# A change to a kernel

A Trainium2 kernel in Tile for eight cores. Each change is traced through the code before it is run; then its result is given, and at the end why.

## The reference

~~~python
import numpy as np
import jax
import jax.numpy as jnp
def _softmax(x, axis=-1):
    return jax.nn.softmax(x, axis=axis)
def _gelu(x):
    return jax.nn.gelu(x, approximate=True)
def _silu(x):
    return jax.nn.silu(x)
def _sigmoid(x):
    return jax.nn.sigmoid(x)
def _layernorm(x, axis=-1, eps=1e-05):
    m = jnp.mean(x, axis=axis, keepdims=True)
    v = jnp.var(x, axis=axis, keepdims=True)
    return (x - m) / jnp.sqrt(v + eps)
def _scatter_add(tgt, idx, src, axis=0):
    return tgt.at[idx].add(src)
def _segment_sum(src, seg, n):
    return jax.ops.segment_sum(src, seg, n)
kernel_name = 'mk_seq_postln_d1_jaxref_r8_a663a2'
def setup_float32(seed: int=0):
    np.random.seed(seed)
    _w = jnp.asarray
    def _L0_attn_setup():
        import jax, jax.numpy as jnp
        import numpy as np
        BATCH, SEQ, EMBED = (8, 128, 256)
        HEADS, LATENT = (16, 64)
        HEAD_DIM = EMBED // HEADS
        NOPE = HEAD_DIM // 4
        ROPE_D = HEAD_DIM - NOPE
        THETA = 10000.0
        def _rope_tables(seq_len):
            freqs = 1.0 / THETA ** (jnp.arange(0, ROPE_D, 2, dtype=jnp.float32) / ROPE_D)
            emb = jnp.arange(seq_len, dtype=jnp.float32)[:, None] * freqs[None, :]
            return (jnp.cos(emb), jnp.sin(emb))
        def _apply_rope(x, cos, sin):
            xe, xo = (x[..., ::2], x[..., 1::2])
            return jnp.concatenate([xe * cos - xo * sin, xo * cos + xe * sin], axis=-1)
        key = jax.random.key(0)
        ks = jax.random.split(key, 5)
        x = jax.random.normal(ks[0], (BATCH, SEQ, EMBED), jnp.float32)
        Wq = jax.random.normal(ks[1], (EMBED, EMBED), jnp.float32) * 0.02
        Wkv_down = jax.random.normal(ks[2], (EMBED, LATENT), jnp.float32) * 0.02
        Wk_up = jax.random.normal(ks[3], (LATENT, EMBED), jnp.float32) * 0.02
        Wv_up = jax.random.normal(ks[4], (LATENT, EMBED), jnp.float32) * 0.02
        return {'x': x, 'Wq': Wq, 'Wkv_down': Wkv_down, 'Wk_up': Wk_up, 'Wv_up': Wv_up}
    _L0_attn_in = _L0_attn_setup()
    def _L0_ffn_setup():
        import jax, jax.numpy as jnp
        import numpy as np
        DIM = 256
        INTER = 176
        N_EXPERTS = 16
        TOP_K = 2
        N_SHARED = 2
        SHARED_INTER = N_SHARED * INTER
        def _swiglu(t, wa, wb, wo):
            h = jax.nn.silu(t @ wa.T) * (t @ wb.T)
            return h @ wo.T
        key = jax.random.key(0)
        ks = jax.random.split(key, 9)
        s = 0.02
        return {'x': jax.random.normal(ks[0], (4, 256, DIM), dtype=jnp.float32), 'gate_w': jax.random.normal(ks[1], (N_EXPERTS, DIM), dtype=jnp.float32) * s, 'w1': jax.random.normal(ks[2], (N_EXPERTS, INTER, DIM), dtype=jnp.float32) * s, 'w2': jax.random.normal(ks[3], (N_EXPERTS, DIM, INTER), dtype=jnp.float32) * s, 'w3': jax.random.normal(ks[4], (N_EXPERTS, INTER, DIM), dtype=jnp.float32) * s, 'sw1': jax.random.normal(ks[5], (SHARED_INTER, DIM), dtype=jnp.float32) * s, 'sw2': jax.random.normal(ks[6], (DIM, SHARED_INTER), dtype=jnp.float32) * s, 'sw3': jax.random.normal(ks[7], (SHARED_INTER, DIM), dtype=jnp.float32) * s}
    _L0_ffn_in = _L0_ffn_setup()
    _d = {'L0_attn_x': _L0_attn_in['x'], 'L0_attn_Wq': _L0_attn_in['Wq'], 'L0_attn_Wkv_down': _L0_attn_in['Wkv_down'], 'L0_attn_Wk_up': _L0_attn_in['Wk_up'], 'L0_attn_Wv_up': _L0_attn_in['Wv_up'], 'L0_ffn_gate_w': _L0_ffn_in['gate_w'], 'L0_ffn_w1': _L0_ffn_in['w1'], 'L0_ffn_w2': _L0_ffn_in['w2'], 'L0_ffn_w3': _L0_ffn_in['w3'], 'L0_ffn_sw1': _L0_ffn_in['sw1'], 'L0_ffn_sw2': _L0_ffn_in['sw2'], 'L0_ffn_sw3': _L0_ffn_in['sw3']}
    _x0 = _d['L0_attn_x']
    _d['L0_attn_x'] = jax.random.normal(jax.random.fold_in(jax.random.key(0), 1), (1, 2048, 256), dtype=_x0.dtype)
    del _x0
    return _d
def reference_float32(L0_attn_x, L0_attn_Wq, L0_attn_Wkv_down, L0_attn_Wk_up, L0_attn_Wv_up, L0_ffn_gate_w, L0_ffn_w1, L0_ffn_w2, L0_ffn_w3, L0_ffn_sw1, L0_ffn_sw2, L0_ffn_sw3):
    def _L0_attn_ref(x, Wq, Wkv_down, Wk_up, Wv_up):
        import jax, jax.numpy as jnp
        import numpy as np
        BATCH, SEQ, EMBED = (8, 128, 256)
        HEADS, LATENT = (16, 64)
        HEAD_DIM = EMBED // HEADS
        NOPE = HEAD_DIM // 4
        ROPE_D = HEAD_DIM - NOPE
        THETA = 10000.0
        def _rope_tables(seq_len):
            freqs = 1.0 / THETA ** (jnp.arange(0, ROPE_D, 2, dtype=jnp.float32) / ROPE_D)
            emb = jnp.arange(seq_len, dtype=jnp.float32)[:, None] * freqs[None, :]
            return (jnp.cos(emb), jnp.sin(emb))
        def _apply_rope(x, cos, sin):
            xe, xo = (x[..., ::2], x[..., 1::2])
            return jnp.concatenate([xe * cos - xo * sin, xo * cos + xe * sin], axis=-1)
        B, S, E = x.shape
        q = (x @ Wq).reshape(B, S, HEADS, HEAD_DIM).transpose(0, 2, 1, 3)
        q_nope, q_rope = (q[..., :NOPE], q[..., NOPE:])
        c_kv = x @ Wkv_down
        k = (c_kv @ Wk_up).reshape(B, S, HEADS, HEAD_DIM).transpose(0, 2, 1, 3)
        v = (c_kv @ Wv_up).reshape(B, S, HEADS, HEAD_DIM).transpose(0, 2, 1, 3)
        k_nope, k_rope = (k[..., :NOPE], k[..., NOPE:])
        cos, sin = _rope_tables(S)
        q_rope = _apply_rope(q_rope, cos, sin)
        k_rope = _apply_rope(k_rope, cos, sin)
        qf = jnp.concatenate([q_nope, q_rope], axis=-1)
        kf = jnp.concatenate([k_nope, k_rope], axis=-1)
        scale = jnp.float32(1.0 / np.sqrt(HEAD_DIM))
        scores = jnp.einsum('bhqd,bhkd->bhqk', qf, kf) * scale
        causal = jnp.triu(jnp.ones((S, S), dtype=bool), k=1)
        scores = jnp.where(causal, -jnp.inf, scores)
        weights = jax.nn.softmax(scores, axis=-1)
        out = jnp.einsum('bhqk,bhkd->bhqd', weights, v)
        return out.transpose(0, 2, 1, 3).reshape(B, S, E)
    def _L0_ffn_ref(x, gate_w, w1, w2, w3, sw1, sw2, sw3):
        import jax, jax.numpy as jnp
        import numpy as np
        DIM = 256
        INTER = 176
        N_EXPERTS = 16
        TOP_K = 2
        N_SHARED = 2
        SHARED_INTER = N_SHARED * INTER
        def _swiglu(t, wa, wb, wo):
            h = jax.nn.silu(t @ wa.T) * (t @ wb.T)
            return h @ wo.T
        shape = x.shape
        t = x.reshape(-1, DIM)
        scores = jax.nn.softmax(t @ gate_w.T, axis=-1)
        weights, indices = jax.lax.top_k(scores, TOP_K)
        y = jnp.zeros_like(t)
        for e in range(N_EXPERTS):
            w_e = jnp.sum(jnp.where(indices == e, weights, 0.0), axis=-1)
            y = y + _swiglu(t, w1[e], w3[e], w2[e]) * w_e[:, None]
        z = _swiglu(t, sw1, sw3, sw2)
        return (y + z).reshape(shape)
    x = L0_attn_x
    x = _layernorm(x + _L0_attn_ref(x, L0_attn_Wq, L0_attn_Wkv_down, L0_attn_Wk_up, L0_attn_Wv_up), axis=-1)
    x = _layernorm(x + _L0_ffn_ref(x, L0_ffn_gate_w, L0_ffn_w1, L0_ffn_w2, L0_ffn_w3, L0_ffn_sw1, L0_ffn_sw2, L0_ffn_sw3), axis=-1)
    return x
_drawn_inputs = setup_float32
def setup_float32(seed=0):
    import zlib
    import numpy as np
    out = dict(_drawn_inputs(seed))
    spreads = {}
    factors = {'L0_attn_Wq': 8.0,
     'L0_attn_Wkv_down': 8.0,
     'L0_attn_Wk_up': 8.0,
     'L0_attn_Wv_up': 8.0,
     'L0_ffn_gate_w': 8.0,
     'L0_ffn_w1': 8.0,
     'L0_ffn_w2': 8.0,
     'L0_ffn_w3': 8.0,
     'L0_ffn_sw1': 2.893,
     'L0_ffn_sw2': 2.868,
     'L0_ffn_sw3': 2.863}
    for name, (base, spread) in spreads.items():
        noise = np.random.default_rng([zlib.crc32(name.encode()), seed]).standard_normal(out[name].shape)
        drawn = base * np.exp(spread * noise) if base else spread * noise
        out[name] = jnp.asarray(drawn.astype(out[name].dtype))
    for name, factor in factors.items():
        out[name] = (out[name] * factor).astype(out[name].dtype)
    return out
def setup_inputs():
    return {k: jnp.asarray(v).astype(jnp.bfloat16) for k, v in setup_float32(0).items()}
def reference(**inputs):
    out = reference_float32(**{k: v.astype(jnp.float32) for k, v in inputs.items()})
    return jax.tree.map(lambda v: v.astype(jnp.bfloat16), out)
~~~

## The kernel

This version passes the check below. Parts that the changes do not touch are left out, as marked.

~~~python
import numpy as np
import ml_dtypes
import concourse.bass as bass
import concourse.tile as tile
from concourse import mybir
BF = mybir.dt.bfloat16
F32 = mybir.dt.float32
FR = mybir.dt.float32r
U32 = mybir.dt.uint32
ACT = mybir.ActivationFunctionType
ALU = mybir.AluOpType
ALL = [list(range(8))]
AXES = ("core_a", "core_b", "hbm")
SHIFT = 80.0
def input_shard_spec():
    return {
        "L0_attn_Wq": (None, AXES),
        "L0_attn_Wk_up": (None, AXES),
        "L0_attn_Wv_up": (None, AXES),
        "L0_ffn_w1": (AXES, None, None),
        "L0_ffn_w2": (AXES, None, None),
        "L0_ffn_w3": (AXES, None, None),
        "L0_ffn_sw1": (AXES, None),
        "L0_ffn_sw2": (None, AXES),
        "L0_ffn_sw3": (AXES, None),
    }
def _rope_table():
    freqs = 1.0 / 10000.0 ** (np.arange(0, 12, 2, dtype=np.float32) / 12)
    emb = np.arange(2048, dtype=np.float32)[:, None] * freqs[None, :].astype(np.float32)
    c, s = np.cos(emb), np.sin(emb)
    t = np.zeros((2048, 32), np.float32)
    t[:, :4] = 1.0
    t[:, 4:16:2] = c
    t[:, 5:16:2] = c
    t[:, 18:24] = -s
    t[:, 26:32] = s
    return np.ascontiguousarray(t.reshape(16, 128, 32).transpose(1, 0, 2))
L_MIN = 1e-25
L_MAX = 1e25
def _selectors():
    e = np.zeros((3, 8, 128), np.int64)
    for r in range(8):
        e[0, r], e[1, r] = r, 8 + r
        e[2, r, 0:48], e[2, r, 48:96], e[2, r, 96:128] = r, 8 + r, 16
    e = e.reshape(-1)
    return (e[None, :] == np.arange(17)[:, None]).astype(ml_dtypes.bfloat16)
def kernel(tc, ins, outs):
# ... lines 48 to 53 left out
    g_dram = [nc.dram_tensor(f"g_dram{i}", [16, n], BF) for i, n in enumerate((128, 64))]
# ... lines 55 to 63 left out
    ):
        xT = cp.tile([128, 2, 2048], BF, name="xT")
        wd = cp.tile([128, 2, 64], BF, name="wd")
        nc.sync.dma_start(out=wd[:], in_=ins["L0_attn_Wkv_down"].rearrange("(h p) l -> p h l", p=128))
        wu = cp.tile([64, 64], BF, name="wu")
        nc.scalar.dma_start(out=wu[:, 0:32], in_=ins["L0_attn_Wk_up"][:, :])
        nc.scalar.dma_start(out=wu[:, 32:64], in_=ins["L0_attn_Wv_up"][:, :])
        wall = cp.tile([128, 2, 96], BF, name="wall")
        wlo = cp.tile([128, 2, 64], BF, name="wlo")
        nc.sync.dma_start_transpose(out=xT[:, :, 0:512], in_=xf[0:512, :])
        nc.scalar.dma_start(out=wall[:, :, 0:32], in_=ins["L0_attn_Wq"].rearrange("(h p) c -> p h c", p=128))
        rope = cp.tile([128, 16, 32], F32, name="rope")
# ... lines 76 to 81 left out
        for nm, snm in (("w1", "sw1"), ("w3", "sw3")):
            t = cp.tile([128, 3, 256], BF, name=nm + "n")
            tl = cp.tile([12, 256], BF, name=nm + "l")
# ... lines 85 to 92 left out
        w2n = cp.tile([128, 2, 396], BF, name="w2n")
# ... lines 94 to 98 left out
        gw = cp.tile([16, 256], BF, name="gw")
        nc.sync.dma_start(out=gw[:], in_=ins["L0_ffn_gate_w"][:, :])
        pid = nc.sync.partition_id()
        xo = [cp.tile([n, 256], BF, name=f"xo{i}") for i, n in enumerate((128, 64, 64))]
# ... lines 103 to 105 left out
        sel = cp.tile([17, 3072], BF, name="sel")
        nc.sync.dma_start(out=sel[:], in_=sel_d[:, :])
        idb = cp.tile([128, 128], BF, name="idb")
        idf = cp.tile([128, 128], F32, name="idf")
        nc.gpsimd.memset(idb[:], 1.0)
        nc.gpsimd.affine_select(idb[:], idb[:], pattern=[[-1, 128]], compare_op=ALU.is_equal, fill=0.0, base=0, channel_multiplier=1)
        qk = cp.tile([128, 16, 4, 64], BF, name="qk")
# ... lines 113 to 115 left out
        va = cp.tile([128, 16, 98], FR, name="va")
        vz = cp.tile([128, 49], F32, name="vz")
# ... lines 118 to 122 left out
        iota = cp.tile([128, 16], F32, name="iota")
        nc.gpsimd.iota(iota[:], pattern=[[1, 16]], base=0, channel_multiplier=0, allow_small_or_imprecise_dtypes=True)
        dummy = cp.tile([128, 1], F32, name="dummy")
        mhalf = cp.tile([128, 1], F32, name="mhalf")
        nc.gpsimd.memset(mhalf[:], -0.5)
        gt = cp.tile([17, 64], BF, name="gt")
        gb = [cp.tile([128, 3, 8, n], BF, name=f"gb{i}") for i, n in enumerate((128, 64))]
        for i in range(2):
            nc.gpsimd.memset(gb[i][96:128, 2], 0.5)
        floor = cp.tile([49, 1], F32, name="floor")
        nc.gpsimd.tensor_tensor(floor[:], idf[0:49, 16:17], idf[0:49, 48:49], ALU.add)
        nc.gpsimd.tensor_scalar(floor[:], floor[:], 1e-30, None, ALU.mult)
        okc = cp.tile([128, 3], F32, name="okc")
        nc.gpsimd.memset(okc[:], 0.0)
        ones = cp.tile([128, 16], F32, name="ones")
        nc.gpsimd.memset(ones[:], 1.0)
        wz = cp.tile([128, 512], BF, name="wz")
        nc.vector.memset(wz[:], 0.0)
        def warm(count, cols=512):
            wps = ps_y.tile([128, 512], F32, name="wps", tag="y")
            for _ in range(count):
                nc.tensor.matmul(wps[:, 0:cols], wz[:, 0:128], wz[:, 0:cols], start=True, stop=True)
        def fold_weights():
            warm(5)
            pd = ps_m.tile([64, 256], BF, name="pd", tag="m")
# ... lines 148 to 150 left out
            wdT = cp.tile([64, 256], BF, name="wdT")
            nc.vector.tensor_copy(wdT[:], pd[:])
            pf = ps_m.tile([128, 2, 64], F32, name="pf", tag="m")
# ... lines 154 to 158 left out
        pending = []
        def flush():
            todo = pending[:]
            pending.clear()
            for fn in todo:
                fn()
        qT = cp.tile([128, 2048], BF, name="qT")
        kT = cp.tile([128, 2048], BF, name="kT")
        def qkv(j):
            js = slice(4 * j, 4 * j + 4)
            pq = ps_m.tile([128, 4, 96], F32, name="pq", tag="m")
            for i in range(4):
                for h in range(2):
                    xt = xT[:, h, 512 * j + 128 * i:512 * j + 128 * i + 128]
                    nc.tensor.matmul(pq[:, i, :], xt, wall[:, h, :], start=h == 0, stop=False)
                    nc.tensor.matmul(pq[:, i, 32:96], xt, wlo[:, h, :], start=False, stop=h == 1)
            nc.scalar.copy(va[:, js, :].rearrange("p t (h c) -> p t h c", h=2)[:, :, :, 0:16], pq[:, :, 64:96].rearrange("p t (h c) -> p t h c", h=2))
            pending.append(lambda: rotate(j, pq))
        def rotate(j, pq):
            js = slice(4 * j, 4 * j + 4)
            src = pq[:, :, 0:64].rearrange("p t (h c) -> p t h c", h=4)
            a = wp.tile([128, 4, 4, 16], F32, name="ra")
            b = wp.tile([128, 4, 4, 16], F32, name="rb")
# ... lines 182 to 192 left out
        def qk_turn(j):
            pr = ps_m.tile([128, 2, 512], BF, name="pr", tag="m")
            for s in (1, 0):
                for i in range(4):
                    nc.tensor.transpose(pr[:, s, 128 * i:128 * i + 128], qk[:, 4 * j + i, 2 * s:2 * s + 2].rearrange("p h c -> p (h c)"), idb[:])
            def evac():
                nc.vector.tensor_copy(kT[:, 512 * j:512 * j + 512], pr[:, 1, :])
                (nc.scalar.copy if j == 0 else nc.vector.tensor_copy)(qT[:, 512 * j:512 * j + 512], pr[:, 0, :])
            pending.append(evac)
        o_send = [cp.tile([n, 8, 34], F32, name=f"o_send{i}") for i, n in enumerate((128, 64, 64))]
        o_recv = [cp.tile([n, 8, 34], F32, name=f"o_recv{i}") for i, n in enumerate((128, 64, 64))]
        class Block:
            def __init__(self, j):
                self.j = j
                self.groups = [[(4 * j + 1, 0, 384, 128), (4 * j + 3, 384, 128, 384)], [(4 * j + 2, 0, 256, 256)]]
                self.groups += [[(kb, 0, 512, 0)] for kb in range(4 * j, -1, -1)]
                self.count = [0, 0]
                self.total = 2 * (4 * j + 4)
                self.po = None
            def scores(self, g):
                j = self.j
                width = sum(s[2] for s in g)
                s_ps = [ps_s.tile([128, 512], F32, name="s_ps", tag="s") for _ in range(2)]
# ... lines 216 to 224 left out
                for h in range(2):
                    p_sb = ppool.tile([128, 512], FR, name="p_sb", tag="p")
# ... lines 227 to 232 left out
            def values(self, g, ps):
                if self.po is None:
                    self.po = [ps_o.tile([49, 512], F32, name="po", tag="o") for _ in range(2)]
# ... lines 236 to 246 left out
            def evacuate(self):
                self.oa = wp.tile([49, 512], F32, name="oa")
                parts = [slice(0, 256), slice(256, 512)] if self.j == 3 else [slice(0, 512)]
                for c in parts:
                    nc.scalar.activation(self.oa[:, c], self.po[0][:, c], ACT.Identity, bias=floor[:])
                def join(c):
                    nc.vector.tensor_tensor(self.oa[:, c], self.oa[:, c], self.po[1][:, c], ALU.add)
                for c in parts:
                    pending.append(lambda c=c: join(c))
            def turn(self):
                j = self.j
                n = 128 if j < 2 else 64
                m = 512 // n
                ot = ps_m.tile([n, m, 64], F32, name="ot", tag="m")
                for i in range(m):
                    nc.tensor.transpose(ot[:, i, 0:49], self.oa[:, n * i:n * i + n], idf[0:49, 0:49])
                dst = o_send[max(j - 1, 0)][:, (4 * j if j < 2 else 0):(4 * j + 4 if j < 2 else 8), :].rearrange("p s (h c) -> p s h c", h=2)
                src = ot[:].rearrange("p s (h c) -> p s h c", h=2)[:, :, :, 0:17]
                pending.append(lambda: nc.vector.tensor_copy(dst, src))
        def exchange(i):
            with tc.collective(replica_groups=ALL, shared_outs=[o_recv[i][:]], sems=1) as cc:
                (recv,) = cc.sems
                blocks[i + 1].turn()
                flush()
                inc = cc.remote_dma_broadcast_einops(o_recv[i][:], o_send[i][:], remote_sem=recv, rearrange="R p S f -> S p R f")
                cc.wait_inc(recv, inc, acquire=[o_recv[i][:]])
        s13 = cp.tile([128, 2, 2, 396], BF, name="s13")
        s2 = cp.tile([128, 3, 256], BF, name="s2")
        s2l = cp.tile([12, 256], BF, name="s2l")
        w13 = cp.tile([128, 8, 2, 2, 396], BF, name="w13")
        w2T = cp.tile([128, 8, 3, 256], BF, name="w2T")
        w2L = cp.tile([96, 256], BF, name="w2L")
        gT = cp.tile([128, 2, 16], BF, name="gT")
        w13L = cp.tile([128, 2, 2, 8, 12], BF, name="w13L")
        def turn_w13(k):
            t, tl = nat[("w1", "w3")[k]]
            pw = ps_m.tile([128, 2, 512], BF, name="pw", tag="m")
            for h in range(2):
                for c in range(3):
                    nc.tensor.transpose(pw[:, h, 128 * c:128 * c + 128], t[:, c, 128 * h:128 * h + 128], idb[:])
                nc.tensor.transpose(pw[:, h, 384:396], tl[:, 128 * h:128 * h + 128], idb[0:12, 0:12])
            pending.append(lambda: nc.scalar.copy(s13[:, k], pw[:, :, 0:396]))
        def turn_w2():
            pw = ps_m.tile([128, 4, 256], BF, name="pw2", tag="m")
            for h in range(2):
                for c in range(3):
                    nc.tensor.transpose(pw[:, c, 128 * h:128 * h + 128], w2n[:, h, 128 * c:128 * c + 128], idb[:])
                nc.tensor.transpose(pw[0:12, 3, 128 * h:128 * h + 128], w2n[:, h, 384:396], idb[:])
            pending.append(lambda: nc.vector.tensor_copy(s2[:], pw[:, 0:3, :]))
            pending.append(lambda: nc.vector.tensor_copy(s2l[:], pw[0:12, 3, :]))
        def gather_w2():
            pg = ps_m.tile([128, 2, 16], BF, name="pg", tag="m")
            for h in range(2):
                nc.tensor.transpose(pg[:, h, :], gw[:, 128 * h:128 * h + 128], idb[0:16, 0:16])
            nc.vector.tensor_copy(gT[:], pg[:])
            with tc.collective(replica_groups=ALL, shared_outs=[w2T[:], w2L[:]], sems=1) as cc:
                (recv,) = cc.sems
                inc = cc.remote_dma_broadcast_einops(w2T[:].rearrange("p r c d -> p r (c d)"), s2[:].rearrange("p c d -> p (c d)"), remote_sem=recv, repeat="R p f -> S p R f")
                inc += cc.remote_dma_broadcast_einops(w2L[:], s2l[:], remote_sem=recv, repeat="R p f -> S (R p) f")
                cc.wait_inc(recv, inc, acquire=[w2T[:], w2L[:]])
        def gather_w13():
            with tc.collective(replica_groups=ALL, shared_outs=[w13[:]], sems=1) as cc:
                (recv,) = cc.sems
                inc = cc.remote_dma_broadcast_einops(w13[:].rearrange("p r a h c -> p r (a h c)"), s13[:].rearrange("p a h c -> p (a h c)"), remote_sem=recv, repeat="R p f -> S p R f")
                cc.wait_inc(recv, inc, acquire=[w13[:]])
        def leftover_w13():
            nc.gpsimd.tensor_copy(w13L[:], w13[:, :, :, :, 384:396].rearrange("p r k h c -> p k h r c"))
        def layernorm(dst, src, n, later=False):
            st = wp.tile([128, 6], F32, name="st")
            nc.vector.bn_stats(st[0:n], src)
            mv = wp.tile([128, 2], F32, name="mv")
            nc.vector.bn_aggr(mv[0:n], st[0:n])
            ve = wp.tile([128, 1], F32, name="ve")
            nc.vector.tensor_scalar(ve[0:n], mv[0:n, 1:2], 1e-5, None, ALU.add)
            rs = wp.tile([128, 1], F32, name="rs")
            nc.gpsimd.tensor_tensor(rs[0:n], ve[0:n], mhalf[0:n], ALU.pow)
            fin = lambda: nc.vector.tensor_scalar(dst, src, mv[0:n, 0:1], rs[0:n], ALU.subtract, ALU.mult)
            pending.append(fin) if later else fin()
        def w13c(k, c, h):
            return w13[:, c % 8, k, h, 128 * (c // 8):128 * (c // 8) + 128] if c < 24 else w13L[:, k, h].rearrange("p r c -> p (r c)")
        class Piece:
            def __init__(self, i):
                self.i, self.n = i, (128, 64, 64)[i]
                n = self.n
                self.base = (0, 1024, 1536)[i]
                self.x1 = cp.tile([n, 256], F32, name=f"x1_{i}")
                self.xh = cp.tile([128, 2, n], BF, name=f"xh_{i}")
                self.hT = cp.tile([128, 25, n], BF, name=f"hT_{i}")
                self.fs = cp.tile([n, 256], BF, name=f"fs_{i}")
                self.fr = cp.tile([n, 8, 256], BF, name=f"fr_{i}")
                self.xl = cp.tile([128, 2, n], BF, name=f"xl_{i}")
                self.y = None
            def norm(self):
                n, i = self.n, self.i
                o = o_recv[i][:].rearrange("p r (h c) -> p r h c", h=2)
                xr = wp.tile([n, 256], F32, name=f"xr{i}", bufs=1)
                rl = wp.tile([n, 8, 2, 1], F32, name=f"rl{i}", bufs=1)
                nc.vector.reciprocal(rl[:], o[:, :, :, 16:17])
                nc.vector.tensor_tensor(xr[:].rearrange("p (r h c) -> p r h c", r=8, h=2), o[:, :, :, 0:16], rl[:].broadcast_to([n, 8, 2, 16]), ALU.mult)
                nc.vector.tensor_tensor(xr[:], xr[:], xo[i][:], ALU.add)
                layernorm(self.x1[:], xr[:], n, True)
            def count(self):
                n, i = self.n, self.i
                l = o_recv[i][:].rearrange("p r (h c) -> p (r h) c", h=2)[:, :, 16]
                ge = wp.tile([n, 16], F32, name="ge", bufs=1)
                nc.vector.tensor_scalar(ge[:], l, L_MIN, None, ALU.is_ge)
                nc.vector.scalar_tensor_tensor(ge[:], l, L_MAX, ge[:], ALU.is_le, ALU.mult, accum_out=okc[0:n, i:i + 1])
            def turn(self):
                n = self.n
                px = ps_m.tile([128, 2, 128], F32, name="px", tag="m")
                for h in range(2):
                    nc.tensor.transpose(px[:, h, 0:n], self.x1[:, 128 * h:128 * h + 128], idf[0:n, 0:n])
                def evac():
                    nc.vector.tensor_copy(self.xh[:], px[:, :, 0:n])
                    nc.vector.tensor_tensor(self.xl[:], px[:, :, 0:n], self.xh[:], ALU.subtract)
                pending.append(evac)
            def gate(self):
                n, i = self.n, self.i
                pl = ps_m.tile([n, 16], F32, name="pl", tag="m")
                k = 0
                for t in (self.xh, self.xl):
                    for h in range(2):
                        nc.tensor.matmul(pl[:], t[:, h, :], gT[:, h, :], start=k == 0, stop=k == 3)
                        k += 1
                pending.extend(self.pick(pl))
            def pick(self, pl):
                n, i = self.n, self.i
                m8 = wp.tile([n, 8], F32, name=f"m8{i}", bufs=1)
                self.nm = wp.tile([n, 1], F32, name=f"nm{i}", bufs=1)
                self.eg = wp.tile([n, 16], F32, name=f"eg{i}", bufs=1)
                self.se = wp.tile([n, 1], F32, name=f"se{i}", bufs=1)
                self.mk = wp.tile([n, 16], F32, name=f"mk{i}", bufs=1)
                i8 = wp.tile([n, 8], U32, name=f"i8{i}", bufs=1)
                fi = wp.tile([n, 2], F32, name=f"fi{i}", bufs=1)
                lg = wp.tile([n, 16], F32, name=f"lg{i}", bufs=1)
                self.lg = lg
                mk = self.mk
                return [
                    lambda: nc.vector.tensor_copy(lg[:], pl[:]),
                    lambda: nc.vector.max(m8[:], lg[:]),
                    lambda: nc.vector.tensor_scalar(self.nm[:], m8[:, 0:1], -1.0, None, ALU.mult),
                    lambda: nc.vector.max_index(i8[:], m8[:], lg[:]),
# ... lines 389 to 392 left out
            def gate_exp(self):
                nc.scalar.activation(self.eg[:], self.lg[:], ACT.Exp, bias=self.nm[:], accum_out=self.se[:])
            def gates(self):
                n, i = self.n, self.i
                re = wp.tile([n, 1], F32, name=f"re{i}", bufs=1)
                nc.vector.reciprocal(re[:], self.se[:])
                nc.vector.tensor_scalar(self.mk[:], self.mk[:], re[:], 0.5, ALU.mult, ALU.mult)
                self.g = wp.tile([n, 17], BF, name=f"g{i}", bufs=1)
                nc.vector.memset(self.g[:, 16:17], 0.5)
                nc.vector.tensor_tensor(self.g[:, 0:16].rearrange("p (w r) -> p r w", w=2), self.eg[:].rearrange("p (r w) -> p r w", w=2), self.mk[:].rearrange("p (r w) -> p r w", w=2), ALU.mult)
            def gate_turn(self):
                n, i = self.n, self.i
                pgt = ps_m.tile([17, n], BF, name="pgt", tag="m")
                nc.tensor.transpose(pgt[:], self.g[:], idb[0:n, 0:n])
                pending.append(lambda: nc.vector.tensor_copy(gt[:], pgt[:]) if i == 2 else self.spread(pgt))
            def spread(self, pgt):
                n, i = self.n, self.i
                gs = wp.tile([16, n], BF, name=f"gs{i}", bufs=1)
                nc.vector.tensor_copy(gs[:], pgt[0:16, :])
                nc.sync.dma_start(out=g_dram[i][:, :], in_=gs[:])
                gd = g_dram[i][:, :].rearrange("(w r) t -> w r t", w=2)
                nc.sync.dma_start(out=gb[i][:, 0:2], in_=gd.unsqueeze(0).broadcast_to([128, 2, 8, n]))
                for w in range(2):
                    nc.sync.dma_start(out=gb[i][48 * w:48 * w + 48, 2], in_=gd[w].unsqueeze(0).broadcast_to([48, 8, n]))
            def spread_pe(self, z):
                n = self.n
                pg = ps_s.tile([128, 8, n], F32, name="pgb", tag="s")
                for c in range(8):
                    nc.tensor.matmul(pg[:, c, :], sel[:, 128 * (8 * z + c):128 * (8 * z + c) + 128], gt[:], start=True, stop=True)
                hT = self.hT[:, 8 * z:8 * z + 8, :]
                gs = wp.tile([128, 8, n], BF, name="gsp", bufs=2)
                nc.scalar.copy(gs[:], pg[:])
                pending.append(lambda: nc.vector.tensor_tensor(hT, hT, gs[:], ALU.mult))
            def up(self, cs, tail, u3_m=False, copy=False, tanh=False):
                n, i = self.n, self.i
                per = (512 if tail else 256) // n
                m = 96 if cs[0] == 24 else 128
                nn = len(cs)
                tanh = tanh or not tail
                if tail:
                    u1 = ps_s.tile([128, per, n], F32, name="u1", tag="s")[0:m, 0:nn]
                    u3 = ps_m.tile([128, per, n], F32, name="u3", tag="m") if u3_m else ps_o.tile([128, per, n], F32, name="u3", tag="o")
                    u3 = u3[0:m, 0:nn]
                else:
                    u = ps_m.tile([128, 2, per, n], F32, name="u", tag="m")
                    u1, u3 = u[0:m, 0, 0:nn], u[0:m, 1, 0:nn]
                for k, u in ((0, u1), (1, u3)):
                    for c in cs:
                        for h in range(2):
                            nc.tensor.matmul(u[:, c - cs[0], :], w13c(k, c, h), self.xh[:, h, :], start=h == 0, stop=h == 1)
                hT = self.hT[0:m, cs[0]:cs[0] + nn, :]
                th = wp.tile([128, per, n], BF, name=f"th{tail}{i}", bufs=3 if tail else 2)[0:m, 0:nn]
                nc.scalar.activation(th, u1, ACT.Tanh if tanh else ACT.Silu, scale=0.5 if tanh else 1.0)
                gain = 2.0 if m == 128 and not tanh else 0.5 if m == 96 and tanh else 1.0
                if copy:
                    t3 = wp.tile([128, per, n], BF, name=f"t3{i}", bufs=2)[0:m, 0:nn]
                    nc.scalar.activation(t3, u3, ACT.Copy, scale=gain)
                    u3, gain = t3, 1.0
                def combine():
                    uu = th
                    if tanh:
                        uu = wp.tile([128, per, n], BF, name=f"uu{tail}{i}", bufs=2)[0:m, 0:nn]
                        nc.vector.scalar_tensor_tensor(uu, th, 1.0, u1, ALU.add, ALU.mult)
                    if gain == 1.0:
                        nc.vector.tensor_tensor(hT, uu, u3, ALU.mult)
                    else:
                        nc.vector.scalar_tensor_tensor(hT, u3, gain, uu, ALU.mult, ALU.mult)
                pending.append(combine)
            def weigh(self, z, pool=False):
                sl = slice(8 * z, 8 * z + 8)
                g = gb[self.i][:, z]
                hT = self.hT[:, sl, :]
                (nc.gpsimd if pool else nc.vector).tensor_tensor(hT, hT, g, ALU.mult)
            def down(self, z):
                n, i = self.n, self.i
                if self.y is None:
                    self.left = 29
                    shape = [128, 256] if n == 128 else [128, 2, n]
                    self.y = ps_y.tile(shape, F32, name="y", tag="y")
                def go(a, b, col, width):
                    start, stop = self.left == 29, self.left == 1
                    if n == 128:
                        nc.tensor.matmul(self.y[:, col:col + width], a, b, start=start, stop=stop, skip_group_check=True)
                    else:
                        for h in range(col // 128, (col + width) // 128):
                            nc.tensor.matmul(self.y[:, h, :], b[:, 128 * h - col:128 * h - col + 128], a, start=start and h == 0, stop=stop and h == 1, skip_group_check=True)
                    self.left -= 1
                for c in (range(8 * z, 8 * z + 8) if z < 3 else [24]):
                    hT = self.hT[:, c, :] if c < 24 else self.hT[0:96, c, :]
                    go(hT, w2T[:, c % 8, c // 8, :] if c < 24 else w2L[:], 0, 256)
                    if c == 0:
                        for t in (self.xh, self.xl):
                            for h in range(2):
                                go(t[:, h, :], idb[:], 128 * h, 128)
            def flip(self):
                ys = wp.tile(list(self.y.shape), F32, name=f"ys{self.i}", bufs=1)
                nc.scalar.copy(ys[:], self.y[:])
                self.y = ys
                if self.n == 64:
                    self.y = ps_m.tile([64, 256], F32, name="yt", tag="m")
                    for h in range(2):
                        nc.tensor.transpose(self.y[:, 128 * h:128 * h + 128], ys[:, h, :], idf[:])
            def close(self):
                layernorm(self.fs[:], self.y[:], self.n)
            def publish(self, close=True):
                n, i = self.n, self.i
                with tc.collective(replica_groups=ALL, shared_outs=[self.fr[:]], sems=1) as cc:
                    (recv,) = cc.sems
                    if close:
                        self.close()
                        inc = cc.remote_dma_broadcast_einops(self.fr[:], self.fs[:], remote_sem=recv, repeat="R p f -> S p R f")
                    cc.wait_inc(recv, inc, acquire=[self.fr[:]])
                nc.sync.dma_start(out=out[self.base:self.base + 8 * n, :].rearrange("(r p) d -> p r d", r=8), in_=self.fr[:])
        cnt_s = cp.tile([16, 3], F32, name="cnt_s")
        cnt_r = cp.tile([16, 8, 3], F32, name="cnt_r")
        flag_f = cp.tile([16, 1], F32, name="flag_f")
        flag = cp.tile([16, 1], mybir.dt.int32, name="flag")
        def tally():
            pc = ps_m.tile([16, 3], F32, name="pc", tag="m")
            nc.tensor.matmul(pc[:], ones[:], okc[:], start=True, stop=True)
            pending.append(lambda: nc.vector.tensor_copy(cnt_s[:], pc[:]))
        def share_tally():
            with tc.collective(replica_groups=ALL, shared_outs=[cnt_r[:]], sems=1) as cc:
                (recv,) = cc.sems
                inc = cc.remote_dma_broadcast_einops(cnt_r[:], cnt_s[:], remote_sem=recv, repeat="R p f -> S p R f")
                cc.wait_inc(recv, inc, acquire=[cnt_r[:]])
        def judge():
            nc.vector.tensor_reduce(flag_f[:], cnt_r[:].rearrange("p r f -> p (r f)"), mybir.AxisListType.X, ALU.add)
            nc.vector.tensor_scalar(flag[:], flag_f[:], 32767.5, None, ALU.is_lt)
        def true_max(j):
            for t in range(4 * j, 4 * j + 4):
                for h in range(2):
                    top = wp.tile([128, 4], F32, name="top")
                    keys = 128 * (t + 1)
                    nch = (keys + 511) // 512
                    for z in range(nch):
                        w = min(512, keys - 512 * z)
                        sp = ps_s.tile([128, 512], F32, name="sp", tag="s")
                        nc.tensor.matmul(
                            sp[:, 0:w], qT[64 * h:64 * h + 48, 128 * t:128 * t + 128], kT[64 * h:64 * h + 48, 512 * z:512 * z + w],
                            start=True, stop=True, tile_position=(64 * h, 0),
                        )
                        ss = ppool.tile([128, 512], F32, name="ss", tag="p")
                        nc.vector.tensor_copy(ss[:, 0:w], sp[:, 0:w])
                        if z == nch - 1:
                            seg = ss[:, w - 128:w]
                            nc.gpsimd.affine_select(seg, seg, pattern=[[-1, 128]], compare_op=ALU.is_ge, fill=-3.0e38, base=0, channel_multiplier=1)
                        nc.vector.tensor_reduce(top[:, z:z + 1], ss[:, 0:w], mybir.AxisListType.X, ALU.max)
                    m = wp.tile([128, 1], F32, name="m")
                    nc.vector.tensor_reduce(m[:], top[:, 0:nch], mybir.AxisListType.X, ALU.max)
                    nc.vector.tensor_scalar(m[:], m[:], -1.0, None, ALU.mult)
                    nc.vector.tensor_copy(qk[:, t, h, 48:49], m[:])
                    nc.vector.tensor_tensor(qk[:, t, h, 49:50], m[:], qk[:, t, h, 48:49], ALU.subtract)
        def start_again():
            for j in range(4):
                true_max(j)
                qk_turn(j)
                flush()
            for j in range(4):
                blocks[j] = bl = Block(j)
                for g in bl.groups:
                    bl.values(g, bl.scores(g))
                bl.evacuate()
                flush()
                if j == 0:
                    bl.turn()
                    flush()
                else:
                    exchange(j - 1)
            for p in P:
                p.y = None
                p.norm()
                flush()
                p.turn()
                flush()
                p.gate()
                flush()
                p.gate_exp()
                p.gates()
                p.gate_turn()
                flush()
                per = 512 // p.n
                for c in list(range(0, 24, per)) + [24]:
                    p.up(list(range(c, c + per)) if c < 24 else [24], True)
                    flush()
                for z in range(3):
                    if p.i < 2:
                        p.weigh(z)
                    else:
                        p.spread_pe(z)
                    flush()
                    p.down(z)
                p.down(3)
                p.flip()
                p.publish()
                flush()
        P = [Piece(i) for i in range(3)]
        blocks = [Block(j) for j in range(4)]
        steps = [(bl, g) for bl in blocks for g in bl.groups]
        last = {}
        for n, (bl, g) in enumerate(steps):
            last[bl.j] = n
        first, second = {}, {}
        def a(step, fn, *args):
            first.setdefault(step, []).append((fn, args))
        def b(step, fn, *args):
            second.setdefault(step, []).append((fn, args))
        e1, e2 = last[1] + 1, last[2] + 1
        a(1, qk_turn, 1)
        a(1, qkv, 2)
# ... lines 603 to 605 left out
        a(4, gather_w13)
        a(4, blocks[0].turn)
        a(5, qk_turn, 2)
        a(7, qk_turn, 3)
# ... lines 610 to 613 left out
        a(e1 + 5, P[0].norm)
        a(e1 + 8, P[0].turn)
        a(e1 + 9, P[0].gate)
        a(e2, P[0].up, [0, 1], False)
        b(e2, P[0].up, [2, 3], False)
        a(e2 + 1, exchange, 1)
        a(e2 + 2, P[0].gate_exp)
        a(e2 + 3, P[0].gates)
        a(e2 + 3, leftover_w13)
        a(e2 + 4, P[0].gate_turn)
        a(e2 + 4, P[0].up, [4, 5], False)
        a(e2 + 5, P[1].norm)
        a(e2 + 6, P[0].up, [6, 7], False)
        a(e2 + 8, P[1].turn)
        a(e2 + 9, P[1].gate)
        a(e2 + 10, P[0].weigh, 0)
        a(e2 + 10, P[0].up, [8, 9], False)
        a(e2 + 11, P[1].gate_exp)
        a(e2 + 12, P[1].gates)
        a(e2 + 12, P[0].count)
        a(e2 + 12, P[1].count)
        a(e2 + 12, P[0].up, [10, 11], False)
        a(e2 + 13, P[1].gate_turn)
        a(e2 + 14, P[0].down, 0)
        def do(fn, *a):
            flush()
            fn(*a)
        fold_weights()
# ... lines 642 to 646 left out
        warm(8, 256)
        flush()
        pending.append(rot1)
        LOOK = 3
# ... lines 651 to 653 left out
        for n, (bl, g) in enumerate(steps):
            flush()
            for fn, args in first.get(n, []):
                do(fn, *args)
            while len(ready) + n < len(steps) and len(ready) <= (2 if steps[n + len(ready)][0].j == 1 else LOOK):
                m = n + len(ready)
                ready[m] = steps[m][0].scores(steps[m][1])
            flush()
            for fn, args in second.get(n, []):
                do(fn, *args)
            bl.values(g, ready.pop(n))
            if n == last[bl.j]:
                if bl.j == 3:
                    nc.scalar.activation(dummy[:], mhalf[:], ACT.Silu)
                bl.evacuate()
        flush()
        o, q, p = P
        def take(fn, *a, **k):
            at = len(pending)
            fn(*a, **k)
            new = pending[at:]
            del pending[at:]
            return new
        def run(*lists):
            lists = [list(x) for x in lists]
            while any(lists):
                for x in lists:
                    if x:
                        x.pop(0)()
        def eighth(c):
            return list(range(8 * c, 8 * c + 8))
        o12 = take(o.up, [12, 13, 14, 15], True, u3_m=True)
        exchange(2)
        run(o12)
        o16 = take(o.up, [16, 17, 18, 19], True)
        o20 = take(o.up, [20, 21, 22, 23], True)
        run(o16)
        o.weigh(1)
        q0 = take(q.up, eighth(0), True)
        o24 = take(o.up, [24], True, u3_m=True)
        run(o20)
        o.weigh(2)
        q8 = take(q.up, eighth(1), True, copy=True)
        run(o24, q0)
        o.down(1)
        o.down(2)
        fin = take(p.norm)
        run(q8, fin)
        o.down(3)
        o.flip()
        run(take(p.turn))
        q24 = take(q.up, [24], True, u3_m=True)
        q16 = take(q.up, eighth(2), True, copy=True)
        nc.scalar.activation(dummy[:], mhalf[:], ACT.Exp)
        pk = take(p.gate)
        run(pk, [p.count, lambda: q.weigh(0)] + q16 + [lambda: q.weigh(1), lambda: q.weigh(2)])
        run(q24)
        p.gate_exp()
        p0 = take(p.up, eighth(0), True, tanh=True, copy=True)
        q.down(0)
        q.down(1)
        p8 = take(p.up, eighth(1), True, tanh=True, copy=True)
        q.down(3)
        q.down(2)
        run(take(tally))
        share_tally()
        p.gates()
        run(p0)
        o.publish()
        p24 = take(p.up, [24], True, u3_m=True, tanh=True, copy=True)
        p16 = take(p.up, eighth(2), True, tanh=True, copy=True)
        run(take(p.gate_turn))
        run(p8, p24)
        s0 = take(p.spread_pe, 0)
        s8 = take(p.spread_pe, 1)
        run(p16, s0, s8)
        q.flip()
        q.publish()
        s16 = take(p.spread_pe, 2)
        p.down(3)
        run(s16)
        for z in range(3):
            p.down(z)
        p.flip()
        judge()
        p.publish()
        bad = nc.values_load(flag[0:1, 0:1], skip_runtime_bounds_check_because="only compared with zero")
        with tc.If(bad > 0):
            start_again()
~~~

## The check

Each version is built for the chip and then run in the instruction-level simulator with its race detector on. The run must end, and the outputs must be finite and agree with the reference within bounds. A version can fail by a data race, a semaphore race, a deadlock, NaN or inf, wrong values, a read of memory that it has not written, or a refusal by the build. The simulator fills memory that was never written with NaN and refuses most reads of bytes that still belong to an earlier tile. Tile gives a tile its slot at its first write; tiles of one tag take their slots in the order in which the code first writes them, while other ready work may be reordered; a deadlock over slots is found when the kernel is built.

## Change 1, to the kernel above

~~~diff
--- before.py
+++ after.py
@@ -324,6 +324,23 @@
             pending.append(fin) if later else fin()
         def w13c(k, c, h):
             return w13[:, c % 8, k, h, 128 * (c // 8):128 * (c // 8) + 128] if c < 24 else w13L[:, k, h].rearrange("p r c -> p (r c)")
+        fs0 = cp.tile([128, 256], BF, name="fs0")
+        fr0 = cp.tile([128, 8, 256], BF, name="fr0")
+        fs12 = cp.tile([64, 2, 256], BF, name="fs12")
+        fr12 = cp.tile([64, 8, 2, 256], BF, name="fr12")
+        def publish(early, fs, fr):
+            with tc.collective(replica_groups=ALL, shared_outs=[fr], sems=1) as cc:
+                (recv,) = cc.sems
+                early()
+                inc = cc.remote_dma_broadcast_einops(fr, fs, remote_sem=recv, repeat="R p f -> S p R f")
+                cc.wait_inc(recv, inc, acquire=[fr])
+        def publish_first():
+            publish(P[0].close, fs0[:], fr0[:])
+            nc.sync.dma_start(out=out[0:1024, :].rearrange("(r p) d -> p r d", r=8), in_=fr0[:])
+        def publish_rest(early):
+            publish(early, fs12[:].rearrange("p z d -> p (z d)"), fr12[:].rearrange("p r z d -> p r (z d)"))
+            for z, eng in ((0, nc.sync), (1, nc.scalar)):
+                eng.dma_start(out=out[1024 + 512 * z:1536 + 512 * z, :].rearrange("(r p) d -> p r d", r=8), in_=fr12[:, :, z])
         class Piece:
             def __init__(self, i):
                 self.i, self.n = i, (128, 64, 64)[i]
@@ -332,8 +349,7 @@
                 self.x1 = cp.tile([n, 256], F32, name=f"x1_{i}")
                 self.xh = cp.tile([128, 2, n], BF, name=f"xh_{i}")
                 self.hT = cp.tile([128, 25, n], BF, name=f"hT_{i}")
-                self.fs = cp.tile([n, 256], BF, name=f"fs_{i}")
-                self.fr = cp.tile([n, 8, 256], BF, name=f"fr_{i}")
+                self.fs = fs0[:] if i == 0 else fs12[:, i - 1]
                 self.xl = cp.tile([128, 2, n], BF, name=f"xl_{i}")
                 self.y = None
             def norm(self):
@@ -458,12 +474,11 @@
                     else:
                         nc.vector.scalar_tensor_tensor(hT, u3, gain, uu, ALU.mult, ALU.mult)
                 pending.append(combine)
-            def weigh(self, z, pool=False):
-                sl = slice(8 * z, 8 * z + 8)
-                g = gb[self.i][:, z]
-                hT = self.hT[:, sl, :]
-                (nc.gpsimd if pool else nc.vector).tensor_tensor(hT, hT, g, ALU.mult)
-            def down(self, z):
+            def weigh(self, cs, pool=False):
+                z, lo, hi = cs[0] // 8, cs[0] % 8, cs[-1] % 8 + 1
+                hT = self.hT[:, cs[0]:cs[-1] + 1, :]
+                (nc.gpsimd if pool else nc.vector).tensor_tensor(hT, hT, gb[self.i][:, z, lo:hi], ALU.mult)
+            def down(self, cs):
                 n, i = self.n, self.i
                 if self.y is None:
                     self.left = 29
@@ -477,7 +492,7 @@
                         for h in range(col // 128, (col + width) // 128):
                             nc.tensor.matmul(self.y[:, h, :], b[:, 128 * h - col:128 * h - col + 128], a, start=start and h == 0, stop=stop and h == 1, skip_group_check=True)
                     self.left -= 1
-                for c in (range(8 * z, 8 * z + 8) if z < 3 else [24]):
+                for c in cs:
                     hT = self.hT[:, c, :] if c < 24 else self.hT[0:96, c, :]
                     go(hT, w2T[:, c % 8, c // 8, :] if c < 24 else w2L[:], 0, 256)
                     if c == 0:
@@ -493,16 +508,7 @@
                     for h in range(2):
                         nc.tensor.transpose(self.y[:, 128 * h:128 * h + 128], ys[:, h, :], idf[:])
             def close(self):
-                layernorm(self.fs[:], self.y[:], self.n)
-            def publish(self, close=True):
-                n, i = self.n, self.i
-                with tc.collective(replica_groups=ALL, shared_outs=[self.fr[:]], sems=1) as cc:
-                    (recv,) = cc.sems
-                    if close:
-                        self.close()
-                        inc = cc.remote_dma_broadcast_einops(self.fr[:], self.fs[:], remote_sem=recv, repeat="R p f -> S p R f")
-                    cc.wait_inc(recv, inc, acquire=[self.fr[:]])
-                nc.sync.dma_start(out=out[self.base:self.base + 8 * n, :].rearrange("(r p) d -> p r d", r=8), in_=self.fr[:])
+                layernorm(self.fs, self.y[:], self.n)
         cnt_s = cp.tile([16, 3], F32, name="cnt_s")
         cnt_r = cp.tile([16, 8, 3], F32, name="cnt_r")
         flag_f = cp.tile([16, 1], F32, name="flag_f")
@@ -577,21 +583,27 @@
                     flush()
                 for z in range(3):
                     if p.i < 2:
-                        p.weigh(z)
+                        p.weigh(list(range(8 * z, 8 * z + 8)))
                     else:
                         p.spread_pe(z)
                     flush()
-                    p.down(z)
-                p.down(3)
+                    p.down(list(range(8 * z, 8 * z + 8)))
+                p.down([24])
                 p.flip()
-                p.publish()
-                flush()
+                if p.i == 0:
+                    publish_first()
+                elif p.i == 1:
+                    p.close()
+                else:
+                    publish_rest(p.close)
         P = [Piece(i) for i in range(3)]
         blocks = [Block(j) for j in range(4)]
         steps = [(bl, g) for bl in blocks for g in bl.groups]
         last = {}
         for n, (bl, g) in enumerate(steps):
             last[bl.j] = n
+        def eighth(c):
+            return list(range(8 * c, 8 * c + 8))
         first, second = {}, {}
         def a(step, fn, *args):
             first.setdefault(step, []).append((fn, args))
@@ -626,7 +638,7 @@
         a(e2 + 6, P[0].up, [6, 7], False)
         a(e2 + 8, P[1].turn)
         a(e2 + 9, P[1].gate)
-        a(e2 + 10, P[0].weigh, 0)
+        a(e2 + 10, P[0].weigh, eighth(0))
         a(e2 + 10, P[0].up, [8, 9], False)
         a(e2 + 11, P[1].gate_exp)
         a(e2 + 12, P[1].gates)
@@ -634,7 +646,8 @@
         a(e2 + 12, P[1].count)
         a(e2 + 12, P[0].up, [10, 11], False)
         a(e2 + 13, P[1].gate_turn)
-        a(e2 + 14, P[0].down, 0)
+        a(e2 + 14, P[0].down, eighth(0))
+        a(e2 + 14, P[0].weigh, [8, 9, 10, 11])
         def do(fn, *a):
             flush()
             fn(*a)
@@ -680,63 +693,67 @@
                 for x in lists:
                     if x:
                         x.pop(0)()
-        def eighth(c):
-            return list(range(8 * c, 8 * c + 8))
         o12 = take(o.up, [12, 13, 14, 15], True, u3_m=True)
         exchange(2)
         run(o12)
         o16 = take(o.up, [16, 17, 18, 19], True)
         o20 = take(o.up, [20, 21, 22, 23], True)
         run(o16)
-        o.weigh(1)
-        q0 = take(q.up, eighth(0), True)
+        o.weigh([16, 17, 18, 19], True)
+        o.weigh([12, 13, 14, 15])
+        q0 = take(q.up, eighth(0), True, copy=True)
         o24 = take(o.up, [24], True, u3_m=True)
         run(o20)
-        o.weigh(2)
+        o.weigh([20, 21, 22, 23], True)
         q8 = take(q.up, eighth(1), True, copy=True)
-        run(o24, q0)
-        o.down(1)
-        o.down(2)
+        q16 = take(q.up, eighth(2), True, copy=True)
+        q24 = take(q.up, [24], True, u3_m=True, copy=True)
+        nc.scalar.activation(dummy[:], mhalf[:], ACT.Exp)
         fin = take(p.norm)
-        run(q8, fin)
-        o.down(3)
-        o.flip()
-        run(take(p.turn))
-        q24 = take(q.up, [24], True, u3_m=True)
-        q16 = take(q.up, eighth(2), True, copy=True)
-        nc.scalar.activation(dummy[:], mhalf[:], ACT.Exp)
+        run(q0, o24)
+        run(fin)
+        xh = take(p.turn)
+        run(q8)
+        o.down([8, 9, 10, 11, 12])
+        run(xh)
+        q.weigh(eighth(0), True)
+        q.weigh(eighth(1), True)
         pk = take(p.gate)
-        run(pk, [p.count, lambda: q.weigh(0)] + q16 + [lambda: q.weigh(1), lambda: q.weigh(2)])
-        run(q24)
+        run(q16)
+        q.weigh(eighth(2), True)
+        run(pk, [lambda: None] + q24 + [p.count])
         p.gate_exp()
-        p0 = take(p.up, eighth(0), True, tanh=True, copy=True)
-        q.down(0)
-        q.down(1)
-        p8 = take(p.up, eighth(1), True, tanh=True, copy=True)
-        q.down(3)
-        q.down(2)
-        run(take(tally))
-        share_tally()
+        p0 = take(p.up, eighth(0), True)
+        p8 = take(p.up, eighth(1), True)
         p.gates()
-        run(p0)
-        o.publish()
-        p24 = take(p.up, [24], True, u3_m=True, tanh=True, copy=True)
-        p16 = take(p.up, eighth(2), True, tanh=True, copy=True)
-        run(take(p.gate_turn))
-        run(p8, p24)
+        gt_ = take(p.gate_turn)
+        tl = take(tally)
+        run(gt_, tl)
         s0 = take(p.spread_pe, 0)
         s8 = take(p.spread_pe, 1)
-        run(p16, s0, s8)
+        o.down([13, 14, 15] + eighth(2) + [24])
+        o.flip()
+        run(p0)
+        p16 = take(p.up, eighth(2), True)
+        run(p8, s0, s8)
+        p24 = take(p.up, [24], True, u3_m=True)
+        share_tally()
+        publish_first()
+        s16 = take(p.spread_pe, 2)
+        for z in range(3):
+            q.down(eighth(z))
+        q.down([24])
         q.flip()
-        q.publish()
-        s16 = take(p.spread_pe, 2)
-        p.down(3)
-        run(s16)
+        run(p16, p24, s16)
+        p.down([24])
+        q.close()
+        judge()
         for z in range(3):
-            p.down(z)
-        p.flip()
-        judge()
-        p.publish()
+            p.down(eighth(z))
+        def end():
+            p.flip()
+            p.close()
+        publish_rest(end)
         bad = nc.values_load(flag[0:1, 0:1], skip_runtime_bounds_check_because="only compared with zero")
         with tc.If(bad > 0):
             start_again()
~~~

### Trace

1. Hunks in order.
- New cp tiles fs0, fr0, fs12 [64,2,256], fr12 [64,8,2,256], and helpers publish, publish_first, publish_rest.
- Piece.fs becomes an AP on those; per-piece fs/fr go.
- weigh and down take chunk lists.
- close writes self.fs; the publish method goes.
- start_again follows suit.
- eighth moves up; step e2+14 gains weigh [8..11].
- The tail is reordered: some weigh on GpSimd, all four q.up use copy=True, p.up uses Silu. Pieces 1 and 2 share one broadcast.

2. Space. Old bytes per partition: fs 3 x 512, fr 3 x 4096. New: 512 + 4096 + 1024 + 8192, the same 13824. t31 already existed; uuTrue2 and t32 disappear. No growth.

3. weigh indices. [8..11] gives z=1, 0:4; [12..15] gives z=1, 4:8; [16..19] gives z=2, 0:4; [20..23] gives z=2, 4:8; eighth(c) gives 0:8. `gb[self.i][:, z, lo:hi]` is [128,4,128] for piece 0's four-chunk calls, [128,8,128] for its eighth(0), and [128,8,64] for piece 1, matching hT. Chunk c is expert row c%8, third c//8, as w13c has it. The GpSimd operands are bf16 in SBUF, so the Trainium skill's ban on PSUM there is not touched.

4. Is each chunk combined, then weighed once, then used? Piece 0: chunks 8-11 come from up at e2+10 and e2+12, flushed before the weigh at e2+14. 12-15 are weighed after run(o12), 16-19 after run(o16), 20-23 after run(o20). down [8..12] follows the weigh of 12; the rest follows all, and run(q0, o24) precedes chunk 24. Piece 1: q0, q8 and q16 are run before their weigh, q24 before q.down([24]). gb[1] is filled by the gate_turn of e2+13. GpSimd writes and PE reads of hT are Tile dependencies on one tile.

5. Accumulation counts. `self.left = 29`. Piece 0: eighth(0) makes 8 + 4 = 12 calls, left 17; [8..12] leaves 12; 3 + 8 + 1 = 12 leaves 0, with stop on chunk 24. Piece 1: 12, 8, 8, 1. Piece 2: chunk 24 first with start, then 12, 8, 8, and stop at chunk 23. For n=64 only h=0 starts; the skill's PSUM page says this clears the bits of the whole bank, so h=1 overwrites on its first write. o.flip precedes q.down and q.flip precedes p.down, so the y tag holds one live accumulator at a time.

6. Gains after dropping tanh for piece 2. Silu on m=128 gives gain 2.0 against the 0.5 in `mk` and in column 16 of g; m=96 gives 1.0 and is not weighed. This equals tanh's (th+1)*u1 = 2 silu with gain 1, and 0.5 for m=96. For q with copy the gain sits in t3: 2.0, and for q24 1.0. Correct.

7. Could slots deadlock? For piece 1, `th` has bufs=3 and `t3` bufs=2, while q0, q8, q16 and q24 are all traced before q0's combine. t3(q16) waits for combine(q0); th(q24) also waits for combine(q0); t3(q24) waits for combine(q8). All of these combines appear later in code. combine(q0) reads th(q0) and t3(q0), which have slots, and writes hT. It needs nothing from q16 or q24. Scheduling is done on leaving the context, and ready vector work can pass a blocked ScalarE write, so is there a cycle? The old tail had such a case: p24 and p16 took t3 of piece 2 before p8's combine, with two slots. Here the graph itself decides: q0's combine and q8's combine have only finished predecessors, so they break both chains.

8. PSUM consequences of that hold. q16's u3 (tag o) stays until t3(q16); q24's u1 (s) until th(q24); q24's u3 (m) until t3(q24). Tag o: o16, o20, q0 in o16's place after run(o16), q8 in o20's after run(o20), q16 in q0's after its copy. Tag m with two slots, the fewest that o12 plus `ot` would need: o24, q24, px (after combine(o24), run earlier), pl (after q24, which waits on combine(q0) and combine(q8)). combine(o24) needs th of piece 0, o12's long released. No edge goes from q0 or q8 back to px, pl or q24. No cycle. The bufs line is not printed; no higher demand than before is seen.

9. Piece 2's tail. p0 and p8 hold two o tiles; run(p0) precedes p16, run(p8) precedes p24, so th has at most two live there. p24's u3 (m) and q's `yt` (m) coexist: two. run(p16, p24, s16) frees p24, q.close reads yt, then p.flip takes m. gsp: s0 and s8 are run before s16. Order in run(p8, s0, s8): p8's combine pops first, so s8 multiplies a finished hT; p0 was run earlier. In run(p16, p24, s16), p16 pops before s16.

10. Definitions before reads. p.turn follows run(fin), which writes x1; p.gate follows run(xh). pk and p.count end before gate_exp and tally. gates follows gate_exp, gate_turn follows gates, gt is written by run(gt_, tl) before spread_pe. cnt_s is written there before share_tally; judge comes after it. The okc rows outside a piece's n are memset.

11. publish_rest. fs12 becomes [64,512] and fr12 [64,8,512], both contiguous merges, under `R p f -> S p R f`. fs12[:, 0] is written by q.close, fs12[:, 1] by p.close inside `early`, both before the broadcast in code on one tile. Does the whole fr arrive before the outputs? `cc.wait_inc(recv, inc, acquire=[fr])` covers all of it with one semaphore and one inc. Output rows 1024-1535 and 1536-2047 match the old bases. PE work inside a collective already occurs in exchange through blocks[i + 1].turn(). The merged AP given to shared_outs is new in form; gather_w2 passes merged APs to the broadcast only. Its bytes are exactly fr12.

12. start_again. For i=1, p.close runs at once, freeing yt; for i=2 publish_rest(p.close) has flip done. `layernorm` without later leaves nothing pending, so dropping the last flush loses nothing. down([24]) ends with left 0.

13. Weighing. No fault is found. The riskiest new places are the over-subscribed th/t3 of piece 1, closed by combine(q0) and combine(q8) depending on no blocked write, and the merged AP in shared_outs, closed by its contiguous shape and the acquire of the same bytes. The forecast is a pass, with residual doubt about a slot deadlock.

Verdict before the run: it passes the check (chance of passing: 81 in 100).

### Result

The version passed the check.

## Why change 1 passed

A near version gave wrong values:

~~~text
AssertionError: relative error 8.511872e-01 > 2e-2
assert 0.8511872263995104 < 0.02
~~~

From that version to this one:

~~~diff
--- before.py
+++ after.py
@@ -648,5 +648,5 @@
         a(e2 + 13, P[1].gate_turn)
         a(e2 + 14, P[0].down, eighth(0))
-        a(e2 + 15, P[0].weigh, [8, 9, 10, 11])
+        a(e2 + 14, P[0].weigh, [8, 9, 10, 11])
         def do(fn, *a):
             flush()
~~~

The change could most easily have broken at the new schedule entry `a(e2 + 14, P[0].weigh, [8, 9, 10, 11])`. It runs only if that step exists.

`a` files work in `first`, and the loop `for n, (bl, g) in enumerate(steps)` reads it with `first.get(n, [])`. Block j has 2 + (4j + 1) groups: 3, 7, 11 and 15, so there are 36 steps, numbered 0 to 35. `last[2]` is 20, `e2` is 21, and `e2 + 14` is 35, the last step. It is reached, and `do` flushes before each call. The ups of chunks 8 to 11 are combined by then, and `o.down([8, 9, 10, 11, 12])` comes only in the tail.

In the near version the key is `e2 + 15`, which is 36. No trip asks for it, and no printed line complains of an unused key. The weigh is never issued, so piece 0's chunks 8 to 11 enter the down matmuls without their gates. The values stay finite but wrong, which fits `relative error 8.511872e-01 > 2e-2`. The message names no tile, but this one line is all that differs.

The deciding rule comes from the code: an entry keyed past the last step is dropped silently.

On a chip. No chip run of this version is shown, and a pass in the simulator leaves that open.

The trace in hindsight. Step 4 decided the case, with each chunk combined, weighed once and then used. It took "the weigh at e2+14" as executed without counting `steps`; the count gives 36, so 35 is the last index. Step 13 therefore named other places as riskiest and missed this one.

The pass settles, for the build and the simulator, step 7's question about the `th` and `t3` slots and step 11's doubt about the merged AP in `shared_outs`. Step 8 rested on pool sizes in left-out lines, "Tag m with two slots", which was a guess; the pass shows only that the slots suffice.

To carry over. When a change adds work to a table keyed by loop step, count the loop's trips and check that the key is at most the last index, because a lookup by step drops later entries without an error.
